# A change to a kernel

A Trainium2 kernel in raw Bass. Each change is traced through the code before it is run; then its result is given, and at the end why.

## The inputs

From the reference program:

~~~python
kernel_name = 'mk_flamingo_gated_d1_seqx_r8_c8f56e'
~~~

The reference program's inputs, by name, type and shape:

~~~text
x: float32 [4, 512, 128]
ctx_1024: float32 [4, 77, 128]
g_xattn: float32 [1]
g_ffn: float32 [1]
L0_xattn_Wq: float32 [128, 128]
L0_xattn_bq: float32 [128]
L0_xattn_Wk: float32 [128, 128]
L0_xattn_bk: float32 [128]
L0_xattn_Wv: float32 [128, 128]
L0_xattn_bv: float32 [128]
L0_xattn_Wo: float32 [128, 128]
L0_xattn_bo: float32 [128]
L0_ffn_Wqkv: float32 [6, 128, 3072]
L0_ffn_q_scale: float32 [6, 64]
L0_ffn_k_scale: float32 [6, 64]
L0_ffn_Wo: float32 [6, 1024, 128]
L0_ffn_ln_g: float32 [6, 128]
L0_ffn_ln_b: float32 [6, 128]
L0_ffn_W1: float32 [6, 128, 682]
L0_ffn_b1: float32 [6, 682]
L0_ffn_W2: float32 [6, 341, 128]
L0_ffn_b2: float32 [6, 128]
~~~

## The kernel

This version passes the check below. Parts that the changes do not touch are left out, as marked.

~~~python
from contextlib import ExitStack
import numpy as np
import concourse.bass as bass
from concourse import mybir
F32 = mybir.dt.float32
BF16 = mybir.dt.bfloat16
ALU = mybir.AluOpType
ACT = mybir.ActivationFunctionType
AX = mybir.AxisListType
P = 128
B, N, C = 4, 512, 128
CTX = 77
DEPTH, HEADS, DH, WIN = 6, 16, 64, 32
INNER = HEADS * DH
DFF = 341
TPG = N // P
GROUPS = DEPTH * B
HALVES = 2
UPG = TPG * HALVES
UNITS = GROUPS * UPG
HU = HEADS // HALVES
HP = HU // 2
UW = HU * DH
NW = P // WIN
BLK = [(0, 128), (128, 128), (256, DFF - 256)]
LN_EPS = 1e-5
NORM_MIN = 1e-12
LN_SHIFT = 2.0 ** 16
TURNS = ["y2", "shift_att", "y3", "shift_ffn", "y0", "ln_t", "gate0", "a1", "y1", "x_t"]
FIRST_TURNS = ["shift_att", "y0", "y1", "x_t"]
LAST_TURNS = ["y2", "y3", "shift_ffn", "ln_t", "gate0", "a1"]
def turn(g, name):
    if isinstance(g, int) and g == 0:
        return FIRST_TURNS.index(name) + 1
    lacking = len(TURNS) - len(FIRST_TURNS)
    order = LAST_TURNS if isinstance(g, int) and g == GROUPS else TURNS
    return len(TURNS) * g - lacking + order.index(name) + 1
# ... lines 38 to 45 left out
    scale = base[None, :] ** power[:, None]
# ... lines 47 to 65 left out
def build(nc, x_in, ctx_in, g_xattn, g_ffn, Wq, bq, Wk, bk, Wv, bv, Wo_x, bo, Wqkv, q_scale, k_scale,
          Wo, ln_g, ln_b, W1, b1, W2, b2, rope_in, mats_in, mask_in, out):
    ctx = ExitStack()
    with ctx:
        def sb(name, shape, dt=F32):
            return ctx.enter_context(nc.sbuf_tensor(name, shape, dt))
        def sem(name):
            return ctx.enter_context(nc.semaphore(name))
        ps = [ctx.enter_context(nc.psum_tensor(f"bank{i}", [P, 512], F32)) for i in range(8)]
        QKV_BANKS, QT_BANK, KT_BANK, SC_BANK, PT_BANK, PV_BANK, SHARED = ps[0:2], ps[2], ps[3], ps[4], ps[5], ps[6], ps[7]
# ... lines 76 to 87 left out
        b2r = sb("b2r", [P, DEPTH, C])
        cols = sb("cols", [P, DEPTH, 8])
        cur = sb("cur", [P, 8])
        x1 = sb("x1", [P, B * TPG, C])
        x = sb("x", [P, B * TPG, C])
        xa = sb("xa", [P, TPG, C])
        xsT = sb("xsT", [P, N])
        xf = sb("xf", [P, TPG, C])
        xn = sb("xn", [P, TPG, C])
        xnT = sb("xnT", [P, N])
# ... lines 98 to 107 left out
        ra = sb("ra", [P, 2 * UW])
        rb = sb("rb", [P, 2 * UW])
        qkn = sb("qkn", [P, 2, 2 * UW])
# ... lines 111 to 121 left out
        pr = sb("pr", [P, 2, UW])
# ... lines 123 to 125 left out
        mx = sb("mx", [P, HU])
# ... lines 127 to 129 left out
        def take(start, groups, width):
            return free[:, start:start + groups * width].rearrange("p (a c) -> p a c", c=width)
# ... lines 132 to 197 left out
        sq_done = sem("sq_done")
        cos_done = sem("cos_done")
        sin_done = sem("sin_done")
        ss_done = sem("ss_done")
        ssm_done = sem("ssm_done")
        ln_done = sem("ln_done")
        seed_done = sem("seed_done")
        newton_done = sem("newton_done")
        rn_done = sem("rn_done")
        rot_done = sem("rot_done")
        qn_done = sem("qn_done")
        kn_done = sem("kn_done")
        qT_mm = sem("qT_mm")
        kT_mm = sem("kT_mm")
        qT_ev = sem("qT_ev")
        kT_ev = sem("kT_ev")
        score_mm = sem("score_mm")
        max_done = sem("max_done")
        sub_done = sem("sub_done")
        exp_done = sem("exp_done")
        sum_done = sem("sum_done")
        rec_done = sem("rec_done")
        pT_mm = sem("pT_mm")
# ... lines 221 to 226 left out
        turn_mm = sem("turn_mm")
        turn_read = sem("turn_read")
        xa_low = sem("xa_low")
        xsT_ev = sem("xsT_ev")
        xf_low = sem("xf_low")
# ... lines 232 to 235 left out
        f_xn = sem("f_xn")
        b2_done = sem("b2_done")
        cur_done = sem("cur_done")
        xnT_done = sem("xnT_done")
# ... lines 240 to 250 left out
        def past(count):
            return max(count, 0) if isinstance(count, int) else count
        def ahead(count):
            return count + 1
        def settle(eng):
            eng.sem_inc(settled, 1)
        def alive(g, s, lag):
            if isinstance(g, int) and g == 0:
                return s >= lag
            if isinstance(g, int) and g == GROUPS:
                return s < lag
            return True
        def has_group(g, back):
            if isinstance(g, int) and g == 0:
                return back == 0
            if isinstance(g, int) and g == GROUPS:
                return back == 1
            return True
        def heads(ap, d=DH):
            return ap.rearrange("p (h d) -> p h d", d=d)
        def spread(ap, n):
            return ap.unsqueeze(2).to_broadcast([P, ap.shape[1], n])
        def vw_count(g, s):
            per_unit = 2 * (NW + 1)
            per_group = per_unit * TPG - 2
            return 16 * (per_group * g + per_unit * (s // HALVES + 1) - 2)
        block = ctx.enter_context(nc.Block())
        @block.sync
        def _(sp):
# ... lines 280 to 303 left out
            def second_weights(layer):
                sp.dma_start(w2[:, 0:2, :], W2[layer, 0:2 * P, :].rearrange("(i p) n -> p i n", p=P)).then_inc(w2_dma, 16)
                sp.dma_start(w2[0:DFF - 2 * P, 2, :], W2[layer, 2 * P:DFF, :]).then_inc(w2_dma, 16)
# ... lines 307 to 317 left out
            def v_copies(g, s):
                U = UPG * g + s
# ... lines 320 to 337 left out
            def next_weights(g):
                q = INNER * 3 // 4
                layer, part = (g // B + 1) % DEPTH, g % B
                place = (g // B + 1) % 2
                sp.dma_start(wqkv[:, place, bass.ds(part * q, q)], Wqkv[layer, :, bass.ds(part * q, q)]).then_inc(w_dma, 16)
                sp.dma_start(wo[:, place, bass.ds(2 * part, 2), :],
                             Wo[layer, bass.ds(2 * P * part, 2 * P), :].rearrange("(k p) n -> p k n", p=P)
                             ).then_inc(w_dma, 16)
            def body(g):
                for s in range(UPG):
                    v_copies(g, s)
                    if s == 4:
                        sp.wait_ge(qkv_mm, past(3 * UPG * g))
                        if has_group(g, 1):
                            sp.wait_ge(turn_mm, turn(g, "y3"))
                        settle(sp)
                        next_weights(g)
                if has_group(g, 1):
                    sp.wait_ge(a_mm, past(2 * g))
                    settle(sp)
                    sp.dma_start(w1[:, 0:2 * DFF], W1[g // B]).then_inc(w1_dma, 16)
                    sp.wait_ge(down_mm, past(g))
                    settle(sp)
                    second_weights(g // B)
# ... lines 362 to 370 left out
        def _(pe):
# ... lines 372 to 423 left out
            def shift(xg, inc):
                pe.matmul(SHARED[:, 0:TPG * 64], down1, xg(0, TPG), start=True, stop=True)
                pe.matmul(SHARED[:, 64:TPG * 64], wrap, xg(0, TPG - 1), start=False, stop=True,
                          skip_group_check=True).then_inc(inc, 1)
            def x_transposes(inc):
                for t in range(TPG):
                    mm = pe.transpose(SHARED[:, t * P:(t + 1) * P], xa[:, t, :], ident)
                mm.then_inc(inc, 1)
# ... lines 432 to 436 left out
            def take_turn(g, name):
                pe.wait_ge(turn_read, past(turn(g, name) - 1))
            def body(g):
                own, prev = has_group(g, 0), has_group(g, 1)
                for s in range(UPG):
                    U = UPG * g + s
# ... lines 443 to 554 left out
                    if prev and s == 6:
# ... lines 556 to 558 left out
                        take_turn(g, "gate0")
                        pe.matmul(SHARED[:, :], gate(0), xnT[:, :], start=True, stop=True).then_inc(turn_mm, 1)
                        if own:
                            pe.wait_ge(qT_ev, past(U))
                        else:
                            pe.wait_ge(oT_ev, UNITS)
                        pe.matmul(QT_BANK[:, :], gate(1), xnT[:, :], start=True, stop=True).then_inc(gate_mm, 1)
                        pe.wait_ge(pT_ev, past(U - 1 if own else UNITS))
                        pe.wait_ge(w1_pad, 1)
                        pe.matmul(PT_BANK[:, :], gate(2), xnT[:, :], start=True, stop=True).then_inc(gate_mm, 1)
                        pe.wait_ge(kT_ev, past(2 * U if own else 2 * UNITS))
                        pe.matmul(KT_BANK[:, :], w1[:, 0:P], xnT[:, :], start=True, stop=True).then_inc(a_mm, 1)
                    if own and s == 7:
                        take_turn(g, "x_t")
                        pe.wait_ge(xa_low, g + 1)
                        x_transposes(turn_mm)
                    if prev and s == 7:
                        if own:
                            pe.wait_ge(pT_ev, past(U - 1))
                        else:
                            pe.wait_ge(gate_read, past(2 * g))
                        pe.wait_ge(u_done, ahead(3 * g))
                        pe.wait_ge(w2_dma, past(32 * g))
                        for t_ in range(TPG):
# ... lines 583 to 591 left out
        def _(act):
            act.wait_ge(small_dma, 16 * 6)
            act.activation(tg[:, :], gcol[:, :], ACT.Tanh).then_inc(tanh_ready, 1)
            act.wait_ge(wxT_mm, 1)
            act.activation(wxT[:, :, :].rearrange("p a c -> p (a c)"), ps[0][:, :], ACT.Copy).then_inc(wxT_ev, 1)
            act.wait_ge(ctxT_mm, 1)
            act.activation(ctxT[:, :, :].rearrange("p b s -> p (b s)"), ps[1][:, 0:B * CTX], ACT.Copy).then_inc(ctxT_ev, 1)
            act.wait_ge(kx_mm, 1)
            act.activation(kxT[:, :, :].rearrange("p b s -> p (b s)"), ps[2][:, 0:B * CTX], ACT.Identity,
                           bias=bcol[:, 1:2]).then_inc(kx_ev, 1)
            act.wait_ge(vx_mm, 1)
            act.activation(vx[:, :, :].rearrange("p b c -> p (b c)"), ps[3][0:CTX, :], ACT.Copy).then_inc(vx_ev, 1)
            with act.Fori(0, B) as b:
                act.wait_ge(a_xnT, b + 1)
                act.activation(xnT[:, :], ps[0][:, :], ACT.Copy).then_inc(a_xnTev, 1)
                act.wait_ge(a_q, b + 1)
                act.activation(xsT[:, :], ps[1][:, :], ACT.Identity, bias=bcol[:, 0:1]).then_inc(a_qev, 1)
                act.wait_ge(a_sub, b + 1)
                act.activation(xf[:, :, 0:CTX], xf[:, :, 0:CTX], ACT.Exp, scale=float(C) ** -0.5).then_inc(a_exp, 1)
                act.wait_ge(a_pT, b + 1)
                act.activation(uT[0:CTX, 0, :], ps[3][0:CTX, :], ACT.Copy).then_inc(a_pTev, 1)
                act.wait_ge(a_rT, b + 1)
                act.activation(uT[:, 1, :], ps[5][:, :], ACT.Copy).then_inc(a_rTev, 1)
            act.wait_ge(b_x, ahead(B * TPG))
            act.activation(xa[:, :, 0:64], x[:, 0:TPG, 0:64], ACT.Copy).then_inc(p_low, 1)
            act.wait_ge(p_xT, 1)
            act.activation(xsT[:, :], SHARED[:, :], ACT.Copy).then_inc(xsT_ev, 1)
            act.wait_ge(zero_ready, 2)
            act.wait_ge(cst_ready, 5)
            act.preload_act_table_set("natural_log_exp_and_others")
            def estimate(U):
                act.wait_ge(ssm_done, past(U))
                act.wait_ge(newton_done, past(2 * (U - 1)))
                act.activation(lnn[:, :], ssm[:, :], ACT.Ln, scale=LN_SHIFT).then_inc(ln_done, 1)
                act.wait_ge(ln_done, past(U))
                act.wait_ge(rn_done, past(U - 1))
                act.activation(seed[:, :], lnn[:, :], ACT.Exp, bias=shift_back[:, 0:1], scale=-0.5).then_inc(seed_done, 1)
            def body(g):
                own, prev = has_group(g, 0), has_group(g, 1)
                for s in range(UPG):
                    U = UPG * g + s
                    if own:
                        act.wait_ge(sq_done, past(U - 1))
                        act.wait_ge(cos_done, past(2 * (U - 1)))
                        act.wait_ge(sin_done, past(2 * (U - 1)))
                        if s % 2 == 0 and alive(g, s, 1):
                            estimate(U)
                        act.wait_ge(qkv_mm, 3 * U + 1)
                        act.activation(qk[:, s % 2, 0:UW], QKV_BANKS[3 * s % 2][:, :], ACT.Copy).then_inc(qkv_ev, 1)
                    if alive(g, s, 1) and (s % 2 == 1 or not own):
                        estimate(U)
                    if own:
                        act.wait_ge(qkv_mm, 3 * U + 2)
                        act.activation(qk[:, s % 2, UW:], QKV_BANKS[(3 * s + 1) % 2][:, :], ACT.Copy).then_inc(qkv_ev, 1)
                    if alive(g, s, 2):
                        act.wait_ge(sub_done, past(U - 1))
                        act.wait_ge(pT_mm, past(U - 3))
                        act.wait_ge(sum_done, past(U - 3))
                        act.activation(pr[:, s % 2, :], pr[:, s % 2, :], ACT.Exp).then_inc(exp_done, 1)
                    if alive(g, s, 3):
                        so = (s - 3) % UPG
                        to, ho = so // HALVES, so % HALVES
                        act.wait_ge(oT_mm, past(U - 2))
                        if alive(g, s, 3 + 2 * HALVES + ho):
                            act.wait_ge(att_res, past(TPG * g + (s - 3) // HALVES - 1))
                        act.activation(oT[:, to % 2, HP * ho:HP * ho + HP, :].rearrange("p k q -> p (k q)"),
                                       QT_BANK[:, :], ACT.Copy).then_inc(oT_ev, 1)
                    if alive(g, s, 2):
                        act.wait_ge(pT_mm, past(U - 1))
                        act.wait_ge(pv_mm, past(U - 3))
                        act.activation(pT[:, s % 2].rearrange("p k q -> p (k q)"), PT_BANK[:, :],
                                       ACT.Copy).then_inc(pT_ev, 1)
                    if alive(g, s, 1):
                        sk = (s - 1) % UPG
                        tk, hk = sk // HALVES, sk % HALVES
                        act.wait_ge(qT_mm, past(U))
                        act.wait_ge(score_mm, past(U - 2))
                        act.activation(qT[:, sk % 2].rearrange("p k q -> p (k q)"), QT_BANK[:, :],
                                       ACT.Copy).then_inc(qT_ev, 1)
                    if alive(g, s, 1):
                        act.wait_ge(kT_mm, past(U))
                        act.wait_ge(score_mm, past(U - 6))
                        for h in range(2):
                            act.activation(kB[64 * h:64 * h + 64, HP * hk:HP * hk + HP, h, WIN + P * tk:WIN + P * tk + P],
                                           KT_BANK[64 * h:64 * h + 64, :].rearrange("p (k q) -> p k q", q=P),
                                           ACT.Copy).then_inc(kT_ev, 1)
                    if own:
                        act.wait_ge(qkv_ev, 3 * U + 2)
                        act.wait_ge(ss_done, past(U))
                        act.activation(sq[:, :], qk[:, s % 2, :], ACT.Square).then_inc(sq_done, 1)
                    if own:
                        act.wait_ge(qkv_mm, 3 * U + 3)
                        if alive(g, s, 2):
                            s2, g2 = (s - 2) % UPG, (g if s >= 2 else g - 1)
                            act.wait_ge(vw_dma[s2 % 2], vw_count(g2, s2))
                        act.activation(vs[:, s % 4], QKV_BANKS[(3 * s + 2) % 2][:, :].rearrange(
                            "p (k h d) -> p h k d", h=2, d=DH), ACT.Copy).then_inc(qkv_ev, 1)
                    if own and s == 3:
                        act.wait_ge(turn_mm, turn(g, "shift_att"))
                        b = (g + 1) % B
                        src = x[:, bass.ds(TPG * b, TPG), 0:64]
                        act.activation(xa[:, :, 0:64], src, ACT.Copy).then_inc(xa_low, 1)
                    if prev and s == 4:
                        act.wait_ge(att_res, past(TPG * g))
                        b = (g + B - 1) % B
                        src = x[:, bass.ds(TPG * b, TPG), 0:64]
                        act.activation(xf[:, :, 0:64], src, ACT.Copy).then_inc(xf_low, 1)
                    if prev and s == 5:
                        act.wait_ge(f_var, past(g))
                        act.activation(f_tmp[:, :], vare[:, :], ACT.Ln).then_inc(f_ln, 1)
                        act.wait_ge(f_ln, past(g))
                        act.activation(f_seed[:, :], f_tmp[:, :], ACT.Exp, scale=-0.5).then_inc(f_seeded, 1)
                    if prev and s == 6:
                        act.preload_act_table(ACT.Gelu)
                        act.wait_ge(cur_done, past(g))
                        act.wait_ge(turn_mm, turn(g, "gate0"))
                        act.activation(uT[:, 0, :], SHARED[:, :], ACT.Gelu, bias=cur[:, 5:6]).then_inc(turn_read, 1)
                        for i, bank in ((1, QT_BANK), (2, PT_BANK)):
                            m = BLK[i][1]
                            act.wait_ge(gate_mm, past(2 * g - 2 + i))
                            act.activation(uT[0:m, i, :], bank[0:m, :], ACT.Gelu,
                                           bias=cur[0:m, 5 + i:6 + i]).then_inc(gate_read, 1)
                        act.preload_act_table_set("natural_log_exp_and_others")
                    if own and s == 7:
                        act.wait_ge(turn_mm, turn(g, "x_t"))
                        act.wait_ge(qkv_mm, 3 * U + 3)
                        act.activation(xsT[:, :], SHARED[:, :], ACT.Copy).then_inc(turn_read, 1)
                        act.wait_ge(turn_read, turn(g, "x_t"))
                        act.sem_inc(xsT_ev, 1)
            body(0)
# ... lines 722 to 725 left out
        def _(dve):
# ... lines 727 to 736 left out
            with dve.Fori(0, B) as b:
                def normalise(src, dst, stat, rst, done):
# ... lines 739 to 747 left out
                    for t in range(TPG):
                        dve.tensor_scalar(dst(t), src(t), mv[:, t, 0:1], rstd[:, t:t + 1], ALU.subtract,
                                          ALU.mult).then_inc(done, 1)
                tile = lambda buf: (lambda t: buf[:, TPG * b + t, :])
                group = bass.ds(TPG * b, TPG)
                dve.wait_ge(b_x, ahead(TPG * b))
                normalise(tile(x1), lambda t: xn[:, t, :], a_stat, a_rstd, a_xn)
                dve.wait_ge(a_sc, b + 1)
                sc = heads(ps[2][:, :], P)[:, :, 0:CTX]
                dve.tensor_reduce(mx4[:, :], sc, AX.X, ALU.max).then_inc(a_mx, 1)
                dve.wait_ge(a_mx, b + 1)
                dve.tensor_tensor(xf[:, :, 0:CTX], sc, spread(mx4[:, :], CTX), ALU.subtract).then_inc(a_sub, 1)
                dve.wait_ge(a_exp, b + 1)
                dve.tensor_reduce(rs4[:, :], xf[:, :, 0:CTX], AX.X, ALU.add).then_inc(a_sum, 1)
                dve.wait_ge(a_sum, b + 1)
                dve.reciprocal(rr4[:, :], rs4[:, :]).then_inc(a_rec, 1)
                dve.wait_ge(a_rec, b + 1)
                dve.tensor_tensor(xf[:, :, 0:CTX], xf[:, :, 0:CTX], spread(rr4[:, :], CTX),
                                  ALU.mult).then_inc(a_pn, 1)
                dve.wait_ge(a_att, b + 1)
                dve.wait_ge(a_xn, 4 * b + 4)
                dve.tensor_tensor(xa[:, :, :], heads(ps[4][:, :], P), xn[:, :, :], ALU.add).then_inc(a_res, 1)
                dve.wait_ge(a_y, b + 1)
                dve.scalar_tensor_tensor(out=x1[:, group, :], in0=heads(ps[6][:, :], P), scalar=tg[:, 0:1],
                                         in1=x1[:, group, :], op0=ALU.mult, op1=ALU.add).then_inc(a_x1, 1)
                dve.wait_ge(a_x1, b + 1)
                normalise(tile(x1), tile(x), b_stat, b_rstd, b_x)
            dve.wait_ge(p_shift, 1)
            dve.tensor_copy(xa[:, :, 64:C], heads(SHARED[:, 0:TPG * 64])).then_inc(p_up, 1)
            def norms(g, s, U):
                dve.wait_ge(seed_done, past(U))
                dve.scalar_tensor_tensor(out=step[:, :], in0=seed[:, :], scalar=-0.5, in1=seed[:, :],
                                         op0=ALU.mult, op1=ALU.mult).then_inc(newton_done, 1)
                dve.wait_ge(newton_done, past(2 * U - 1))
                dve.tensor_tensor(step[:, :], step[:, :], ssm[:, :], ALU.mult).then_inc(newton_done, 1)
                dve.wait_ge(newton_done, past(2 * U))
                dve.wait_ge(kn_done, past(U - 1))
                dve.scalar_tensor_tensor(out=rn[:, :], in0=step[:, :], scalar=1.5, in1=seed[:, :],
                                         op0=ALU.add, op1=ALU.mult).then_inc(rn_done, 1)
                dve.wait_ge(rn_done, past(U))
                dve.wait_ge(rot_done, past(2 * U - 1))
                q = heads(qkn[:, (s - 1) % 2, 0:UW])
                dve.tensor_tensor(q, q, spread(rn[:, 0:HU], DH), ALU.mult).then_inc(qn_done, 1)
            def body(g):
                own, prev = has_group(g, 0), has_group(g, 1)
                for s in range(UPG):
                    U = UPG * g + s
                    if alive(g, s, 2):
                        if s % 2 == 0 and alive(g, s, 1):
                            norms(g, s, U)
                        dve.wait_ge(score_mm, past(U - 1))
                        dve.wait_ge(sub_done, past(U - 2))
                        dve.tensor_reduce(mx[:, :], heads(SC_BANK[:, :]), AX.X, ALU.max).then_inc(max_done, 1)
                        dve.wait_ge(max_done, past(U - 1))
                        dve.wait_ge(exp_done, past(U - 3))
                        dve.tensor_tensor(heads(pr[:, s % 2, :]), heads(SC_BANK[:, :]), spread(mx[:, :], DH),
                                          ALU.subtract).then_inc(sub_done, 1)
                    if alive(g, s, 1) and (s % 2 == 1 or not alive(g, s, 2)):
                        norms(g, s, U)
                    if prev and s == 7:
                        dve.wait_ge(a_mm, past(2 * g - 1))
                        dve.wait_ge(turn_read, turn(g, "gate0"))
                        dve.scalar_tensor_tensor(out=uT[:, 0, :], in0=KT_BANK[:, :], scalar=cur[:, 2:3],
                                                 in1=uT[:, 0, :], op0=ALU.add, op1=ALU.mult).then_inc(u_done, 1)
                    if own:
                        t = s // HALVES
                        if s == 0:
                            dve.wait_ge(table_ready, TPG + g)
                        dve.wait_ge(rot_done, past(2 * U))
                        for i in range(2):
                            dve.wait_ge(qkv_ev, 3 * U + i + 1)
                            table = tables[:, (g // B) % 2, t, 2 * DH * i:2 * DH * i + DH]
                            cut = slice(i * UW, (i + 1) * UW)
                            dve.tensor_tensor(heads(ra[:, cut]), heads(qk[:, s % 2, cut]),
                                              table.unsqueeze(1).to_broadcast([P, HU, DH]),
                                              ALU.mult).then_inc(cos_done, 1)
                    if own and s == 3:
                        dve.wait_ge(turn_mm, turn(g, "shift_att"))
                        dve.tensor_copy(xa[:, :, 64:C], heads(SHARED[:, 0:TPG * 64])).then_inc(turn_read, 1)
                    if prev and s == 5:
                        dve.wait_ge(f_xn, ahead(TPG * (g - 1)))
                        dve.wait_ge(turn_mm, turn(g, "shift_ffn"))
                        dve.tensor_copy(xf[:, :, 64:C], heads(SHARED[:, 0:TPG * 64])).then_inc(turn_read, 1)
                        dve.wait_ge(turn_read, turn(g, "shift_ffn"))
                        dve.wait_ge(xf_low, past(g))
                        settle(dve)
                        for t_ in range(TPG):
                            dve.bn_stats(stats[:, t_, :], xf[:, t_, :]).then_inc(f_stat, 1)
                        dve.wait_ge(f_stat, past(TPG * g))
                        settle(dve)
                        for t_ in range(TPG):
                            dve.bn_aggr(mv[:, t_, :], stats[:, t_, :]).then_inc(f_aggr, 1)
                        dve.wait_ge(f_aggr, past(TPG * g))
                        dve.tensor_scalar(vare[:, :], mv[:, :, 1], LN_EPS, None, ALU.add).then_inc(f_var, 1)
                    if prev and s == 6:
                        dve.wait_ge(f_seeded, past(g))
                        dve.scalar_tensor_tensor(out=f_tmp[:, :], in0=f_seed[:, :], scalar=-0.5, in1=f_seed[:, :],
                                                 op0=ALU.mult, op1=ALU.mult).then_inc(f_newton, 1)
                        dve.wait_ge(f_newton, past(2 * g - 1))
                        dve.tensor_tensor(f_tmp[:, :], f_tmp[:, :], vare[:, :], ALU.mult).then_inc(f_newton, 1)
                        dve.wait_ge(f_newton, past(2 * g))
                        dve.scalar_tensor_tensor(out=rstd[:, :], in0=f_tmp[:, :], scalar=1.5, in1=f_seed[:, :],
                                                 op0=ALU.add, op1=ALU.mult).then_inc(f_rstd, 1)
                        dve.wait_ge(f_rstd, ahead(g))
                        for t_ in range(TPG):
                            dve.tensor_scalar(xn[:, t_, :], xf[:, t_, :], mv[:, t_, 0:1], rstd[:, t_:t_ + 1],
                                              ALU.subtract, ALU.mult).then_inc(f_xn, 1)
                    if prev and s == 7:
                        dve.wait_ge(turn_mm, turn(g, "a1"))
                        dve.wait_ge(gate_read, past(2 * g - 1))
                        dve.scalar_tensor_tensor(out=uT[:, 1, :], in0=SHARED[:, :], scalar=cur[:, 3:4],
                                                 in1=uT[:, 1, :], op0=ALU.add, op1=ALU.mult).then_inc(turn_read, 1)
                        dve.wait_ge(turn_read, turn(g, "a1"))
                        dve.sem_inc(u_done, 1)
                    if alive(g, s, 2):
                        dve.wait_ge(rec_done, past(U - 2))
                        dve.wait_ge(exp_done, past(U - 1))
                        dve.tensor_reduce(rs[:, :], heads(pr[:, s % 2, :]), AX.X, ALU.add).then_inc(sum_done, 1)
                        dve.wait_ge(sum_done, past(U - 1))
                        dve.reciprocal(rr[:, s % 2, :], rs[:, :]).then_inc(rec_done, 1)
                    if own:
                        dve.wait_ge(sin_done, 2 * U + 1)
                        dve.wait_ge(cos_done, 2 * U + 1)
                        dve.wait_ge(kT_mm, past(U - 1))
                        dve.tensor_tensor(qkn[:, s % 2, 0:UW], ra[:, 0:UW], rb[:, 0:UW], ALU.add).then_inc(rot_done, 1)
                        dve.wait_ge(sin_done, 2 * U + 2)
                        dve.wait_ge(cos_done, 2 * U + 2)
                        dve.tensor_tensor(qkn[:, s % 2, UW:], ra[:, UW:], rb[:, UW:], ALU.add).then_inc(rot_done, 1)
                    if prev and s == 6:
                        dve.wait_ge(turn_mm, turn(g, "ln_t"))
                        dve.wait_ge(cur_done, past(g))
                        dve.tensor_scalar(xnT[:, :], SHARED[:, :], cur[:, 0:1], cur[:, 1:2], ALU.mult,
                                          ALU.add).then_inc(turn_read, 1)
                        dve.wait_ge(turn_read, turn(g, "ln_t"))
                        dve.sem_inc(xnT_done, 1)
                    if alive(g, s, 2):
                        dve.wait_ge(rec_done, past(U - 1))
                        dve.wait_ge(pv_mm, past(U - 1))
                        dve.wait_ge(oT_mm, past(U - 2))
                        dve.tensor_tensor(heads(o[:, :]), heads(PV_BANK[:, :]), spread(rr[:, s % 2, :], DH),
                                          ALU.mult).then_inc(o_done, 1)
                    if own:
                        dve.wait_ge(sq_done, U + 1)
                        dve.tensor_reduce(ss[:, :], heads(sq[:, :]), AX.X, ALU.add).then_inc(ss_done, 1)
                        dve.wait_ge(rn_done, past(U))
                        dve.wait_ge(ss_done, U + 1)
                        dve.tensor_scalar(ssm[:, :], ss[:, :], NORM_MIN ** 2, None, ALU.max).then_inc(ssm_done, 1)
                    if s % 2 == 1 and alive(g, s, 4):
                        tile = (s - 4) // 2 % TPG
                        gy = g if s >= 4 else g + B - 1
                        row = x[:, TPG * (gy % B) + tile, :]
                        dve.wait_ge(turn_mm, turn(g, f"y{tile}"))
                        dve.wait_ge(turn_read, past(turn(g, f"y{tile}") - 1))
                        dve.tensor_tensor(row, row, SHARED[:, 0:C], ALU.add).then_inc(turn_read, 1)
                        dve.wait_ge(turn_read, turn(g, f"y{tile}"))
                        dve.sem_inc(att_res, 1)
                    if prev and s == 7:
                        m = BLK[2][1]
                        dve.wait_ge(a_mm, past(2 * g))
                        dve.wait_ge(gate_read, past(2 * g))
                        dve.scalar_tensor_tensor(out=uT[0:m, 2, :], in0=KT_BANK[0:m, :], scalar=cur[0:m, 4:5],
                                                 in1=uT[0:m, 2, :], op0=ALU.add, op1=ALU.mult).then_inc(u_done, 1)
                        b = (g + B - 1) % B
                        rows = x[:, bass.ds(TPG * b, TPG), :]
                        dve.wait_ge(down_mm, past(g))
                        dve.wait_ge(b2_done, past(g))
                        dve.tensor_tensor(rows, rows, heads(PT_BANK[:, :], C), ALU.add).then_inc(down_read, 1)
            body(0)
            with dve.Fori(1, GROUPS) as g:
                body(g)
            body(GROUPS)
            dve.wait_ge(down_read, ahead(GROUPS))
            for b in range(B):
                rows = lambda buf: buf[:, TPG * b:TPG * (b + 1), :].rearrange("p t c -> p (t c)")
                dve.scalar_tensor_tensor(out=rows(x1), in0=rows(x), scalar=tg[:, 1:2], in1=rows(x1),
                                         op0=ALU.mult, op1=ALU.add).then_inc(fin, 1)
        @block.gpsimd
        def _(pool):
# ... lines 926 to 929 left out
            def inverse_root(b, stat, rst):
                pool.wait_ge(stat, 2 * TPG * b + 2 * TPG)
                settle(pool)
                pool.tensor_scalar(vare[:, :], mv[:, :, 1], LN_EPS, None, ALU.add).then_inc(rst, 1)
                pool.wait_ge(rst, 2 * b + 1)
                pool.tensor_tensor(rstd[:, :], vare[:, :], minus_half[:, 0:TPG], ALU.pow).then_inc(rst, 1)
            with pool.Fori(0, B) as b:
                inverse_root(b, a_stat, a_rstd)
                inverse_root(b, b_stat, b_rstd)
            pool.wait_ge(b_x, ahead(B * TPG))
            pool.memset(free, 0.0).then_inc(vw_zero, 1)
            pool.wait_ge(cst_dma, 16 * 9)
            for t in range(TPG):
                pool.tensor_tensor(tables[:, 0, t, :], rope[:, t, :], scales[:, 0, :], ALU.mult).then_inc(table_ready, 1)
            def body(g):
                own, prev = has_group(g, 0), has_group(g, 1)
                for s in range(UPG):
                    U = UPG * g + s
                    if own:
                        t = s // HALVES
                        if s == 0:
                            pool.wait_ge(table_ready, TPG + g)
                        for i in range(2):
                            pool.wait_ge(qkv_ev, 3 * U + i + 1)
                            pool.wait_ge(rot_done, past(2 * U))
                            settle(pool)
                            table = tables[:, (g // B) % 2, t, 2 * DH * i + DH:2 * DH * (i + 1)]
                            cut = slice(i * UW, (i + 1) * UW)
                            halves = lambda ap: ap.rearrange("p (h a d) -> p h a d", a=2, d=DH // 2)
                            pool.tensor_tensor(
                                halves(rb[:, cut]), halves(qk[:, s % 2, cut])[:, :, ::-1, :],
                                table.rearrange("p (a d) -> p a d", a=2).unsqueeze(1).to_broadcast([P, HU, 2, DH // 2]),
                                ALU.mult).then_inc(sin_done, 1)
                        pool.wait_ge(rot_done, 2 * U + 2)
                        pool.wait_ge(rn_done, U + 1)
                        settle(pool)
                        k = heads(qkn[:, s % 2, UW:])
                        pool.tensor_tensor(k, k, spread(rn[:, HU:], DH), ALU.mult).then_inc(kn_done, 1)
                    if prev and s == 4:
                        if isinstance(g, int):
                            pool.wait_ge(cols_dma, 16 * 9)
                        pool.wait_ge(u_done, ahead(3 * (g - 1)))
                        pool.tensor_copy(cur[:, :], cols[:, (g - 1) // B, :]).then_inc(cur_done, 1)
                        pool.wait_ge(turn_mm, turn(g, "shift_ffn"))
                        pool.wait_ge(xf_low, past(g))
                        settle(pool)
                        b = (g + B - 1) % B
                        rows = x[:, bass.ds(TPG * b, TPG), :]
                        pool.tensor_tensor(rows, rows, b2r[:, (g - 1) // B, :].unsqueeze(1).to_broadcast([P, TPG, C]),
                                           ALU.add).then_inc(b2_done, 1)
                    if own and s == 7:
                        layer, place, part = (g // B + 1) % DEPTH, (g // B + 1) % 2, g % B
                        pool.wait_ge(cos_done, past(2 * UPG * g))
                        settle(pool)
                        pool.tensor_tensor(tables[:, place, part, :], rope[:, part, :], scales[:, layer, :],
                                           ALU.mult).then_inc(table_ready, 1)
            pool.wait_ge(cols_dma, 16 * 9)
            body(0)
            with pool.Fori(1, GROUPS) as g:
                body(g)
            body(GROUPS)
_INS = ["x", "ctx_1024", "g_xattn", "g_ffn", "L0_xattn_Wq", "L0_xattn_bq", "L0_xattn_Wk", "L0_xattn_bk", "L0_xattn_Wv",
        "L0_xattn_bv", "L0_xattn_Wo", "L0_xattn_bo", "L0_ffn_Wqkv", "L0_ffn_q_scale", "L0_ffn_k_scale", "L0_ffn_Wo",
        "L0_ffn_ln_g", "L0_ffn_ln_b", "L0_ffn_W1", "L0_ffn_b1", "L0_ffn_W2", "L0_ffn_b2"]
def kernel(**inputs):
# ... lines 995 to 1002 left out
    for name, a in given:
        arrays[f"in_{name}_dram"] = a
        args.append(nc.dram_tensor(f"in_{name}_dram", a.shape, _mybir.dt.from_np(a.dtype), kind="ExternalInput").ap())
    out = nc.dram_tensor("out_0_dram", (B, N, C), _mybir.dt.float32, kind="ExternalOutput").ap()
# ... lines 1007 to 1010 left out
~~~

## The check

Each version is built for the chip and then run in the instruction-level simulator with its race detector on. The run must end, and the outputs must be finite and agree with the reference within bounds. A version can fail by a data race, a semaphore race, a deadlock, NaN or inf, wrong values, a read of memory that it has not written, or a refusal by the build. The simulator fills memory that was never written with NaN and refuses most reads of bytes that still belong to an earlier tile. The race detector takes semaphore waits and drains, with what follows from them, as order. Queue order serves between TensorE's matmuls and transposes, except in the row-tile case below; on another engine it does not order a compute instruction's write after an earlier compute instruction's read, whatever the distance. It also counts as data races, when nothing orders them, two engines on one PSUM bank and 32-partition quadrant, reads included; two matmuls from different row tiles of one tiling mode into one bank and quadrant; and two Pool instructions in which different Q7 cores both read or both write the same 16 partitions, the cores being counted from each operand's start partition. A wait on an engine's compute instruction covers its earlier compute instructions. Most reads of SBUF or PSUM bytes last written under another tensor's name are refused, padding included.

## Change 1, to the kernel above

~~~diff
--- before.py
+++ after.py
@@ -204,7 +204,8 @@
         seed_done = sem("seed_done")
         newton_done = sem("newton_done")
         rn_done = sem("rn_done")
-        rot_done = sem("rot_done")
+        rotq_done = sem("rotq_done")
+        rotk_done = sem("rotk_done")
         qn_done = sem("qn_done")
         kn_done = sem("kn_done")
         qT_mm = sem("qT_mm")
@@ -619,6 +620,13 @@
             act.wait_ge(zero_ready, 2)
             act.wait_ge(cst_ready, 5)
             act.preload_act_table_set("natural_log_exp_and_others")
+            def exponentials(g, s):
+                U = UPG * g + s
+                if alive(g, s, 2):
+                    act.wait_ge(sub_done, past(U - 1))
+                    act.wait_ge(pT_mm, past(U - 3))
+                    act.wait_ge(sum_done, past(U - 3))
+                    act.activation(pr[:, s % 2, :], pr[:, s % 2, :], ACT.Exp).then_inc(exp_done, 1)
             def estimate(U):
                 act.wait_ge(ssm_done, past(U))
                 act.wait_ge(newton_done, past(2 * (U - 1)))
@@ -631,11 +639,13 @@
                 for s in range(UPG):
                     U = UPG * g + s
                     if own:
+                        if s % 2 == 0 and alive(g, s, 1):
+                            estimate(U)
+                        if s == 0:
+                            exponentials(g, s)
                         act.wait_ge(sq_done, past(U - 1))
                         act.wait_ge(cos_done, past(2 * (U - 1)))
                         act.wait_ge(sin_done, past(2 * (U - 1)))
-                        if s % 2 == 0 and alive(g, s, 1):
-                            estimate(U)
                         act.wait_ge(qkv_mm, 3 * U + 1)
                         act.activation(qk[:, s % 2, 0:UW], QKV_BANKS[3 * s % 2][:, :], ACT.Copy).then_inc(qkv_ev, 1)
                     if alive(g, s, 1) and (s % 2 == 1 or not own):
@@ -643,11 +653,15 @@
                     if own:
                         act.wait_ge(qkv_mm, 3 * U + 2)
                         act.activation(qk[:, s % 2, UW:], QKV_BANKS[(3 * s + 1) % 2][:, :], ACT.Copy).then_inc(qkv_ev, 1)
-                    if alive(g, s, 2):
-                        act.wait_ge(sub_done, past(U - 1))
-                        act.wait_ge(pT_mm, past(U - 3))
-                        act.wait_ge(sum_done, past(U - 3))
-                        act.activation(pr[:, s % 2, :], pr[:, s % 2, :], ACT.Exp).then_inc(exp_done, 1)
+                    if s > 0 or not own:
+                        exponentials(g, s)
+                    if own and s == 3:
+                        act.wait_ge(turn_mm, turn(g, "shift_att"))
+                        act.activation(xa[:, :, 64:C], heads(SHARED[:, 0:TPG * 64]), ACT.Copy).then_inc(turn_read, 1)
+                    if prev and s == 5:
+                        act.wait_ge(f_xn, ahead(TPG * (g - 1)))
+                        act.wait_ge(turn_mm, turn(g, "shift_ffn"))
+                        act.activation(xf[:, :, 64:C], heads(SHARED[:, 0:TPG * 64]), ACT.Copy).then_inc(turn_read, 1)
                     if alive(g, s, 3):
                         so = (s - 3) % UPG
                         to, ho = so // HALVES, so % HALVES
@@ -675,6 +689,13 @@
                             act.activation(kB[64 * h:64 * h + 64, HP * hk:HP * hk + HP, h, WIN + P * tk:WIN + P * tk + P],
                                            KT_BANK[64 * h:64 * h + 64, :].rearrange("p (k q) -> p k q", q=P),
                                            ACT.Copy).then_inc(kT_ev, 1)
+                    if prev and s == 6:
+                        act.wait_ge(turn_mm, turn(g, "ln_t"))
+                        act.wait_ge(cur_done, past(g))
+                        act.activation(xnT[:, :], SHARED[:, :], ACT.Identity, bias=cur[:, 1:2],
+                                       scale=cur[:, 0:1]).then_inc(turn_read, 1)
+                        act.wait_ge(turn_read, turn(g, "ln_t"))
+                        act.sem_inc(xnT_done, 1)
                     if own:
                         act.wait_ge(qkv_ev, 3 * U + 2)
                         act.wait_ge(ss_done, past(U))
@@ -785,25 +806,29 @@
                 dve.scalar_tensor_tensor(out=rn[:, :], in0=step[:, :], scalar=1.5, in1=seed[:, :],
                                          op0=ALU.add, op1=ALU.mult).then_inc(rn_done, 1)
                 dve.wait_ge(rn_done, past(U))
-                dve.wait_ge(rot_done, past(2 * U - 1))
+                dve.wait_ge(rotq_done, past(U))
                 q = heads(qkn[:, (s - 1) % 2, 0:UW])
                 dve.tensor_tensor(q, q, spread(rn[:, 0:HU], DH), ALU.mult).then_inc(qn_done, 1)
+            def head(g, s):
+                U = UPG * g + s
+                if s % 2 == 0 and alive(g, s, 1):
+                    norms(g, s, U)
+                if alive(g, s, 2):
+                    dve.wait_ge(score_mm, past(U - 1))
+                    dve.wait_ge(sub_done, past(U - 2))
+                    dve.tensor_reduce(mx[:, :], heads(SC_BANK[:, :]), AX.X, ALU.max).then_inc(max_done, 1)
+                    dve.wait_ge(max_done, past(U - 1))
+                    dve.wait_ge(exp_done, past(U - 3))
+                    dve.tensor_tensor(heads(pr[:, s % 2, :]), heads(SC_BANK[:, :]), spread(mx[:, :], DH),
+                                      ALU.subtract).then_inc(sub_done, 1)
+                if s % 2 == 1 and alive(g, s, 1):
+                    norms(g, s, U)
             def body(g):
                 own, prev = has_group(g, 0), has_group(g, 1)
                 for s in range(UPG):
                     U = UPG * g + s
-                    if alive(g, s, 2):
-                        if s % 2 == 0 and alive(g, s, 1):
-                            norms(g, s, U)
-                        dve.wait_ge(score_mm, past(U - 1))
-                        dve.wait_ge(sub_done, past(U - 2))
-                        dve.tensor_reduce(mx[:, :], heads(SC_BANK[:, :]), AX.X, ALU.max).then_inc(max_done, 1)
-                        dve.wait_ge(max_done, past(U - 1))
-                        dve.wait_ge(exp_done, past(U - 3))
-                        dve.tensor_tensor(heads(pr[:, s % 2, :]), heads(SC_BANK[:, :]), spread(mx[:, :], DH),
-                                          ALU.subtract).then_inc(sub_done, 1)
-                    if alive(g, s, 1) and (s % 2 == 1 or not alive(g, s, 2)):
-                        norms(g, s, U)
+                    if s > 0:
+                        head(g, s)
                     if prev and s == 7:
                         dve.wait_ge(a_mm, past(2 * g - 1))
                         dve.wait_ge(turn_read, turn(g, "gate0"))
@@ -813,7 +838,8 @@
                         t = s // HALVES
                         if s == 0:
                             dve.wait_ge(table_ready, TPG + g)
-                        dve.wait_ge(rot_done, past(2 * U))
+                        dve.wait_ge(rotq_done, past(U))
+                        dve.wait_ge(rotk_done, past(U))
                         for i in range(2):
                             dve.wait_ge(qkv_ev, 3 * U + i + 1)
                             table = tables[:, (g // B) % 2, t, 2 * DH * i:2 * DH * i + DH]
@@ -821,13 +847,8 @@
                             dve.tensor_tensor(heads(ra[:, cut]), heads(qk[:, s % 2, cut]),
                                               table.unsqueeze(1).to_broadcast([P, HU, DH]),
                                               ALU.mult).then_inc(cos_done, 1)
-                    if own and s == 3:
-                        dve.wait_ge(turn_mm, turn(g, "shift_att"))
-                        dve.tensor_copy(xa[:, :, 64:C], heads(SHARED[:, 0:TPG * 64])).then_inc(turn_read, 1)
                     if prev and s == 5:
                         dve.wait_ge(f_xn, ahead(TPG * (g - 1)))
-                        dve.wait_ge(turn_mm, turn(g, "shift_ffn"))
-                        dve.tensor_copy(xf[:, :, 64:C], heads(SHARED[:, 0:TPG * 64])).then_inc(turn_read, 1)
                         dve.wait_ge(turn_read, turn(g, "shift_ffn"))
                         dve.wait_ge(xf_low, past(g))
                         settle(dve)
@@ -869,17 +890,7 @@
                         dve.wait_ge(sin_done, 2 * U + 1)
                         dve.wait_ge(cos_done, 2 * U + 1)
                         dve.wait_ge(kT_mm, past(U - 1))
-                        dve.tensor_tensor(qkn[:, s % 2, 0:UW], ra[:, 0:UW], rb[:, 0:UW], ALU.add).then_inc(rot_done, 1)
-                        dve.wait_ge(sin_done, 2 * U + 2)
-                        dve.wait_ge(cos_done, 2 * U + 2)
-                        dve.tensor_tensor(qkn[:, s % 2, UW:], ra[:, UW:], rb[:, UW:], ALU.add).then_inc(rot_done, 1)
-                    if prev and s == 6:
-                        dve.wait_ge(turn_mm, turn(g, "ln_t"))
-                        dve.wait_ge(cur_done, past(g))
-                        dve.tensor_scalar(xnT[:, :], SHARED[:, :], cur[:, 0:1], cur[:, 1:2], ALU.mult,
-                                          ALU.add).then_inc(turn_read, 1)
-                        dve.wait_ge(turn_read, turn(g, "ln_t"))
-                        dve.sem_inc(xnT_done, 1)
+                        dve.tensor_tensor(qkn[:, s % 2, 0:UW], ra[:, 0:UW], rb[:, 0:UW], ALU.add).then_inc(rotq_done, 1)
                     if alive(g, s, 2):
                         dve.wait_ge(rec_done, past(U - 1))
                         dve.wait_ge(pv_mm, past(U - 1))
@@ -907,6 +918,9 @@
                         dve.wait_ge(gate_read, past(2 * g))
                         dve.scalar_tensor_tensor(out=uT[0:m, 2, :], in0=KT_BANK[0:m, :], scalar=cur[0:m, 4:5],
                                                  in1=uT[0:m, 2, :], op0=ALU.add, op1=ALU.mult).then_inc(u_done, 1)
+                    if own and s == 7:
+                        head(g + 1, 0)
+                    if prev and s == 7:
                         b = (g + B - 1) % B
                         rows = x[:, bass.ds(TPG * b, TPG), :]
                         dve.wait_ge(down_mm, past(g))
@@ -941,6 +955,14 @@
             pool.wait_ge(cst_dma, 16 * 9)
             for t in range(TPG):
                 pool.tensor_tensor(tables[:, 0, t, :], rope[:, t, :], scales[:, 0, :], ALU.mult).then_inc(table_ready, 1)
+            def add_b2(g):
+                pool.wait_ge(turn_mm, turn(g, "shift_ffn"))
+                pool.wait_ge(xf_low, past(g))
+                settle(pool)
+                b = (g + B - 1) % B
+                rows = x[:, bass.ds(TPG * b, TPG), :]
+                pool.tensor_tensor(rows, rows, b2r[:, (g - 1) // B, :].unsqueeze(1).to_broadcast([P, TPG, C]),
+                                   ALU.add).then_inc(b2_done, 1)
             def body(g):
                 own, prev = has_group(g, 0), has_group(g, 1)
                 for s in range(UPG):
@@ -951,7 +973,8 @@
                             pool.wait_ge(table_ready, TPG + g)
                         for i in range(2):
                             pool.wait_ge(qkv_ev, 3 * U + i + 1)
-                            pool.wait_ge(rot_done, past(2 * U))
+                            pool.wait_ge(rotq_done, past(U))
+                            pool.wait_ge(rotk_done, past(U))
                             settle(pool)
                             table = tables[:, (g // B) % 2, t, 2 * DH * i + DH:2 * DH * (i + 1)]
                             cut = slice(i * UW, (i + 1) * UW)
@@ -960,7 +983,14 @@
                                 halves(rb[:, cut]), halves(qk[:, s % 2, cut])[:, :, ::-1, :],
                                 table.rearrange("p (a d) -> p a d", a=2).unsqueeze(1).to_broadcast([P, HU, 2, DH // 2]),
                                 ALU.mult).then_inc(sin_done, 1)
-                        pool.wait_ge(rot_done, 2 * U + 2)
+                        pool.wait_ge(cos_done, 2 * U + 2)
+                        pool.wait_ge(sin_done, 2 * U + 2)
+                        pool.wait_ge(kT_mm, past(U - 1))
+                        settle(pool)
+                        pool.tensor_tensor(qkn[:, s % 2, UW:], ra[:, UW:], rb[:, UW:], ALU.add).then_inc(rotk_done, 1)
+                        if prev and s == 5:
+                            add_b2(g)
+                        pool.wait_ge(rotk_done, U + 1)
                         pool.wait_ge(rn_done, U + 1)
                         settle(pool)
                         k = heads(qkn[:, s % 2, UW:])
@@ -970,13 +1000,8 @@
                             pool.wait_ge(cols_dma, 16 * 9)
                         pool.wait_ge(u_done, ahead(3 * (g - 1)))
                         pool.tensor_copy(cur[:, :], cols[:, (g - 1) // B, :]).then_inc(cur_done, 1)
-                        pool.wait_ge(turn_mm, turn(g, "shift_ffn"))
-                        pool.wait_ge(xf_low, past(g))
-                        settle(pool)
-                        b = (g + B - 1) % B
-                        rows = x[:, bass.ds(TPG * b, TPG), :]
-                        pool.tensor_tensor(rows, rows, b2r[:, (g - 1) // B, :].unsqueeze(1).to_broadcast([P, TPG, C]),
-                                           ALU.add).then_inc(b2_done, 1)
+                    if prev and not own and s == 5:
+                        add_b2(g)
                     if own and s == 7:
                         layer, place, part = (g // B + 1) % DEPTH, (g // B + 1) % 2, g % B
                         pool.wait_ge(cos_done, past(2 * UPG * g))
~~~

### Trace

1. Hunks in order.
- `rot_done` becomes `rotq_done` and `rotk_done`.
- ACT gains `exponentials(g, s)`. At own s=0 it and the even `estimate` precede the `sq/cos/sin_done` waits and the q copy.
- ACT gains the copies SHARED→`xa[:, :, 64:C]` (s=3) and SHARED→`xf[:, :, 64:C]` (s=5), and the affine SHARED→`xnT` (s=6).
- DVE `head(g, s)` gathers norms, max and subtract. The s=0 head moves to the end of s=7 as `head(g + 1, 0)`, ahead of the PT_BANK addition.
- DVE loses the SHARED copies, the affine and the k rotation add. Pool gains the k add into `qkn[:, s % 2, UW:]`, and `add_b2` moves from s=4 to s=5.

2. Does `head` run once per unit? In `body(0)`, s=0 formerly had neither lag alive, so nothing is lost. At s=7 `head(1, 0)` runs, with both lags alive. In the loop g+1 is not an int, so all is alive. At g=23 it stands for group 24, where s=0 < 1 and 0 < 2 were alive too. `body(24)` starts heads at s=1: norms no (1<1 false), max yes. The counts are unchanged.

3. Is there a wait cycle around `head(g + 1, 0)`? Take g=1, U'=16. Norms waits `seed_done` 16, from ACT's estimate(16), which needs `ssm_done` 16 (DVE at U=15, earlier in s=7) and `newton_done` 30. ACT reaches it after its s=7 x_t copy. x_t's turn needs y1 read, and y1's DVE block precedes the third u product and head. Norms also waits `kn_done` 15, units up to 14: Pool's kn(14) needs `rn_done` 15, from norms(15) at the top of s=7. `rotq_done` 16 is posted in s=7. That part closes.

4. Down projection: PE waits `u_done` ahead(3g), and all three increments stand before head. `down_read` now comes after sub_done 15. A PE wait on it guards PT_BANK, whose next transposes need unit 14's exponential and so follow its score. The placement of that wait is in left-out PE lines; nothing printed puts it before the score.

5. ACT at s=0: `exponentials` waits `sub_done` 15, hence `score_mm` 15 (unit 14), before releasing QKV bank 0. Could PE need the release first? Chunk 0 uses bank 0, freed by s=7's k copy; chunk 1 uses bank 1, freed by s=7's v copy; chunk 2 needs the q copy that now waits. A cycle exists only if PE issues unit 14's score after chunk 2 of unit 16. Unit 14's qT and kT are evacuated by ACT in s=7, before its v copy, so the score is available earlier. The PE order is left out; this remains a residual risk.

6. Exponential hazards: `pr[:, 0]` retains waits `sub_done`, `pT_mm` U-3 and `sum_done` U-3. Estimate retains `newton_done` 2(U-1), which implies the previous seed Exp has read `lnn`, and `rn_done` U-1, which covers DVE's read of `seed`. Moving it before the qk waits removes none of these.

7. s=3 copy. PE writes SHARED, ACT waits `turn_mm` shift_att, reads and increments `turn_read`. `xa` readers were x_transposes of the prior x_t turn, which precede shift_att on PE. The next x_transposes wait `xa_low`, incremented by a later ACT instruction, so the high half is covered too. `heads(SHARED[:, 0:256])` is [128,4,64], equal to the destination.
Can this block ACT? It stands before oT, pT, qT and kT copies of s=3. If PE's shift_att followed PV of s=3 there would be a cycle. Old DVE waited for it before its sum and reciprocal, so it precedes what needs those; that alone does not exclude PV. The exact PE slot is left out.

8. s=5 copy. The wait on `f_xn` ahead(4(g-1)) covers DVE's reads of the old `xf`, and the prologue's `xf` columns 64..76 were read by PE before `a_pT`, on which ACT waited. DVE's bn_stats waits `turn_read` shift_ffn and `xf_low`. Old Pool waited for shift_ffn in s=4, before any s=5 sin product, so that matmul does not need Pool's s=5 output. Whether it needs ACT's s=5 evacuations is again left out.

9. `turn_read` with mixed engines: can increments meet a wait out of order? Each mm takes its turn after the previous read count, and each read waits its own `turn_mm`. For y3, turn_mm y3 requires ACT's shift_att read. Only one increment is possible at a time, and no two engines share the SHARED bank.

10. xnT affine on ACT: `cur[:, 0:1]` and `cur[:, 1:2]` are [P,1] SBUF scale and bias; the Trainium skill's ScalarE page gives func(scale*in + bias), the same value. Identity was used already, and is filler in every table set. Prior readers of xnT are PE matmuls before this ln_t, so `turn_mm` covers them. `xnT_done` follows a wait on turn_read. Pool's rewrite of `cur` waits `u_done`; DVE's third product waits `gate_read` 2g, a later ACT instruction than the affine. Progress: ACT has issued kT copies of s=6, which the `a_mm` matmul into KT_BANK wants; f_xn comes from DVE earlier in s=6. Old DVE had the affine before `o`, so PE's ln_t does not wait on s=6's o. It closes.

11. Pool k add. It waits `cos_done` 2U+2 (ra), `sin_done` 2U+2 (own rb), `kT_mm` U-1 (transposes of U-2 in the slot). At U=0: 2, 2, 0; at U=9: 20, 20, 8. DVE overwrites ra after both counts reach U; Pool overwrites rb after the same two. kn waits `rotk_done` U+1. All operands are SBUF and start at partition 0, so Q7 cores keep their own partitions. PSUM is untouched.

12. Does rotk add a cycle? DVE cos(U+1) waits rotk(U); Pool before it waits kn(U-1), needing `rn_done` U from DVE's head for U, before cos(U). At s=5 rotk precedes add_b2, so DVE cos at s=6 is not held by it. ACT's qk overwrite waits cos and sin directly, so DVE's lost sin 2U+2 wait leaves no reader uncovered.

13. add_b2: x rows of g-1 after shift_ffn (y3 added, PE read) and after ACT's xf_low read. The PT addition waits `b2_done`. In group 24 the `not own` branch runs it; g=0 has none. One call per group 1..24. The delayed PT addition touches only group g-1's rows, and y rows of the next group are other rows.

14. Remaining DVE order: `q` in norms waits `rotq_done` U, where unit U-1's add is the U-th increment. The former 2U-1 is the same instruction. Every printed `rot_done` use is replaced.

15. Weighing: no data hazard survives on the printed lines. The riskiest access is Pool's new write of qkn's k half, closed by `pool.wait_ge(kT_mm, past(U - 1))` with the cos and sin waits. What remains is a hang through PE's left-out order, at s=0 or at the early shift waits. The retention of the late place for all but s=0 fits an order that allows it. The forecast is a pass, with deadlock the main alternative.

Verdict before the run: it passes the check (chance of passing: 73 in 100).

### Result

The version passed the check.

## Why change 1 passed

A near version deadlocked:

~~~text
DeadlockException: Deadlock detected!
simulate(): machine quiescent with 7 timeline(s) still parked — deadlock:
  Core 0: ACT waits for DVE, DVE waits for ACT.
  The program has branches, so an instruction said to be still to come may never run.
  Core 0: ACT is stuck at I-2476 (RegisterAlu, just before kernel.py:629): sub_done (Sem174) is 6 and must be >= 7. DVE I-3468 (TensorTensor, kernel.py:822) would add 1, but comes 9 instructions after I-3454, where DVE is stuck; 9 more instructions would add to it.
[cut]
~~~

From that version to this one:

~~~diff
--- before.py
+++ after.py
@@ -640,4 +640,6 @@
                     U = UPG * g + s
                     if own:
+                        if s % 2 == 0 and alive(g, s, 1):
+                            estimate(U)
                         if s == 0:
                             exponentials(g, s)
@@ -645,6 +647,4 @@
                         act.wait_ge(cos_done, past(2 * (U - 1)))
                         act.wait_ge(sin_done, past(2 * (U - 1)))
-                        if s % 2 == 0 and alive(g, s, 1):
-                            estimate(U)
                         act.wait_ge(qkv_mm, 3 * U + 1)
                         act.activation(qk[:, s % 2, 0:UW], QKV_BANKS[3 * s % 2][:, :], ACT.Copy).then_inc(qkv_ev, 1)
~~~

The easiest place to break was the ACT order at an own group's s=0. DVE now runs `head(g + 1, 0)` at the end of s=7. With s even it calls `norms` first, and `norms` opens with `dve.wait_ge(seed_done, past(U))`. Only after that come the max and the subtract that increments `sub_done`.

`seed_done` comes from ACT's `estimate(U)`, while `exponentials(g, 0)` waits `sub_done` at `past(U - 1)`. So `estimate(U)` must stand before `exponentials(g, s)`, and this version places it there.

The near version had them reversed. At g=1, U=8, ACT waits for `sub_done` 7. Group 0 made six subtracts (s=2 to 7), which is the message's 6. DVE's seventh, I-3468, comes 9 instructions after I-3454, where DVE is stuck. The message, as far as it is printed, does not name that wait; very likely it is `seed_done` 8, whose producer `estimate(8)` stands behind ACT's stuck wait. The only difference between the versions is the place of `estimate`, which confirms the cycle.

The rule comes from the code and the message: waits on one in-order engine stream block everything behind them. In the kernel before the change the even `estimate` also stood before the exponential.

The trace in hindsight. The forecast was right, but the deciding order was only half tested. Step 3 followed `head(g + 1, 0)` to `seed_done` and `estimate(16)`, and step 5 had `exponentials` waiting for `sub_done` 15. Neither joined them to say that `estimate` must come first; step 1 lists both moves without their mutual order. Step 15 looked for a hang only through PE's order, whereas the near version's cycle is ACT with DVE alone.

Steps 4, 5, 7 and 8 rested partly on left-out PE lines, and step 15 on a guess about intent. The pass settles those doubts for the simulator: PE's score, shift and down-projection order makes no deadlock there. A run on a chip was not run.

To carry over. When an engine's wait is hoisted across a loop boundary, list the producers behind it on the other engine and check that each stands before that engine's own wait for the hoisted result, here `estimate` before `exponentials`.
